# A change to a kernel

A Trainium2 kernel in raw Bass. Each change is traced through the code before it is run; then its result is given, and at the end why.

## The inputs

From the reference program:

~~~python
kernel_name = 'mk_flamingo_gated_d1_seqx_r8_b656b7'
~~~

The reference program's inputs, by name, type and shape:

~~~text
x: float32 [32, 100, 256]
ctx_2048: float32 [32, 1444, 256]
g_xattn: float32 [1]
g_ffn: float32 [1]
L0_xattn_Wq: float32 [256, 256]
L0_xattn_bq: float32 [256]
L0_xattn_Wk: float32 [256, 256]
L0_xattn_bk: float32 [256]
L0_xattn_Wv: float32 [256, 256]
L0_xattn_bv: float32 [256]
L0_xattn_Wo: float32 [256, 256]
L0_xattn_bo: float32 [256]
L0_ffn_Wr: float32 [256, 12]
L0_ffn_br: float32 [12]
L0_ffn_w1: float32 [12, 256, 640]
L0_ffn_b1: float32 [12, 640]
L0_ffn_w2: float32 [12, 640, 256]
L0_ffn_b2: float32 [12, 256]
L0_ffn_Wp1: float32 [256, 128]
L0_ffn_bp1: float32 [128]
L0_ffn_Wp2: float32 [128, 1]
L0_ffn_bp2: float32 [1]
~~~

## The kernel

This version passes the check below. Parts that the changes do not touch are left out, as marked.

~~~python
import concourse.bass as bass
from concourse import mybir
from contextlib import ExitStack
F32 = mybir.dt.float32
F32R = mybir.dt.float32r
I32 = mybir.dt.int32
U32 = mybir.dt.uint32
ALU = mybir.AluOpType
ACT = mybir.ActivationFunctionType
AX = mybir.AxisListType
B, SQ, D, T = 32, 100, 256, 1444
NH, HD = 16, 16
KD = D // 128
NT = (T + 127) // 128
TW = [min(128, T - 128 * i) for i in range(NT)]
TPC = 4
NC = NT // TPC
CW = [sum(TW[TPC * j:TPC * j + TPC]) for j in range(NC)]
NP = NH // 2
UH = 4
MAXES = NC * NH
VW = HD + 1
SCALE = 1.0 / float(HD) ** 0.5
EPS = 1e-5
NE, TOPK, FF = 12, 3, 640
FM = FF // 128
RT = 256
TILES = (B * SQ * TOPK + NE * (RT - 1)) // RT
REGION = B * SQ + RT
XW = D + NE + 1
SLOTS = TOPK * B * SQ
NCMP = (B * SQ + RT - 1) // RT
AT_MAX, AT_NEG, AT_SCORE, AT_PV, AT_POST = 8, 20, 22, 23, 35
FIRST, LAST = -8, NT * (B - 1) + 48
PROBS = 6
SMALL = {-3: "xq", -2: "qt", 20: "nm", 35: "ut", 36: "at", 37: "o", 39: "xt", 40: "lg", 44: "px"}
CONST_SLOT = 3
def batch_at(g, offset):
    return (g - offset) // NT if (g - offset) % NT == 0 and 0 <= g - offset < NT * B else None
def tile_at(g, offset):
    return divmod(g - offset, NT) if 0 <= g - offset < NT * B else (None, None)
def small_jobs(g):
    jobs = [(kind, batch_at(g, at)) for at, kind in SMALL.items() if batch_at(g, at) is not None]
    jobs.sort(key=lambda job: job[0] != "nm")
    return jobs + [("const", 0)] * (g == CONST_SLOT)
SMALL_NO = {job: n for n, job in enumerate(job for g in range(FIRST, LAST) for job in small_jobs(g))}
def wait(eng, sem, value):
    if not isinstance(value, int) or value > 0:
        eng.wait_ge(sem, value)
def program(nc, x, ctxT, g_xattn, g_ffn, wqT, bq, wkT, bk, wvT, bv, woT, bo, wr, br,
            w1, b1, w2, b2, wp1, bp1, wp2, bp2, out):
    xs = nc.dram_tensor("rows_by_expert", [NE * REGION, XW], F32, kind="Internal").ap()
    ys = nc.dram_tensor("results_by_token", [1 + SLOTS + TILES * RT, D], F32, kind="Internal").ap()
    x1s = nc.dram_tensor("after_attention", [B, SQ, D], F32, kind="Internal").ap()
    qd = nc.dram_tensor("queries", [2, 32, 2 * KD, 4, SQ], F32, kind="Internal").ap()
    with ExitStack() as ctx:
        counts = ctx.enter_context(nc.sbuf_tensor("counts", [SQ, 2 * NE], F32))
        attention(nc, x, ctxT, g_xattn, wqT, bq, wkT, bk, wvT, bv, woT, bo, wr, br,
                  xs, x1s, qd, counts)
        experts(nc, xs, ys, x1s, counts, g_ffn, w1, b1, w2, b2, wp1, bp1, wp2, bp2, out)
def attention(nc, x, ctxT, g_xattn, wqT, bq, wkT, bk, wvT, bv, woT, bo, wr, br,
              xs, x1s, qd, counts):
    with ExitStack() as ctx:
        def sb(name, shape, dt=F32):
            return ctx.enter_context(nc.sbuf_tensor(name, shape, dt))
        def pb(name, shape):
            return ctx.enter_context(nc.psum_tensor(name, shape, F32))
        def sem(name):
            return ctx.enter_context(nc.semaphore(name))
        w_qo = sb("w_qo", [128, 2, KD, D])
        w_hi = sb("w_hi", [128, 2, KD, D], F32R)
        w_lo = sb("w_lo", [128, 2, KD, D], F32R)
# ... lines 73 to 81 left out
        tri = sb("tri", [SQ, SQ])
        ones = sb("ones", [SQ, SQ])
        lower = sb("lower", [SQ, NE, NE])
        kth = sb("kth", [SQ, TOPK, NE])
        base = sb("base", [SQ, NE])
        slots_i = sb("slots_i", [SQ, TOPK, NE], I32)
        slots = sb("slots", [SQ, TOPK, NE])
        slot_of = sb("slot_of", [SQ, TOPK, NE])
        half = sb("half", [SQ, 1])
        eps = sb("eps", [SQ, 1])
        zero = sb("zero_col", [128, 1])
        ctx_raw = sb("ctx_raw", [128, KD, 128 * TPC])
        ctx_hi = sb("ctx_hi", [128, KD, T], F32R)
        ctx_lo = sb("ctx_lo", [128, KD, T], F32R)
        k_hi = sb("k_hi", [128, KD, 128 * TPC], F32R)
        k_lo = sb("k_lo", [128, KD, 128 * TPC], F32R)
        k_stack = [sb(f"k_stack{p}", [97, NP, T], F32R) for p in range(2)]
        q_stack = [sb(f"q_stack{p}", [97, NP, 2 * SQ], F32R) for p in range(3)]
        v_ones = [sb(f"v_ones{p}", [128, NT, NH, VW]) for p in range(2)]
        w_kv = v_ones[1][:].rearrange("p t h v -> p (t h v)")[:, 0:2 * KD * D].rearrange(
            "p (i k o) -> p i k o", i=2, k=KD)
        probs = sb("probs", [128, PROBS, UH * SQ])
        x_in = sb("x_in", [SQ, D])
        stats1 = sb("stats1", [SQ, 6])
# ... lines 106 to 108 left out
        q_hl = sb("q_hl", [128, 2, KD, SQ], F32R)
        max_part = [sb(f"max_part{p}", [SQ, NH, NC]) for p in range(2)]
        neg_max = sb("neg_max", [SQ, NH])
        neg_max_rows = sb("neg_max_rows", [NH, SQ], F32R)
        pv_out = sb("pv_out", [128, 4 * SQ])
        bv_wide = pv_out[:, 0:KD * SQ].rearrange("p (k s) -> p k s", k=KD)
# ... lines 115 to 142 left out
        v_ps = pb("v_ps", [128, 512])
        k_ps = pb("k_ps", [128, 512])
        small_ps = pb("small_ps", [128, 512])
        pv_ps = pb("pv_ps", [128, 512])
        kv_in = sem("kv_in")
        weights_in = sem("weights_in")
        const_ready = sem("const_ready")
        split_w = sem("split_w")
# ... lines 151 to 156 left out
        ones_rows = sem("ones_rows")
        ctx_in = sem("ctx_in")
        ctx_hi_ready = sem("ctx_hi_ready")
        ctx_split = sem("ctx_split")
        v_done = sem("v_done")
        v_read = sem("v_read")
# ... lines 163 to 181 left out
        exp_done = sem("exp_done")
        pv_done = sem("pv_done")
        pv_read = sem("pv_read")
        res_loaded = sem("res_loaded")
# ... lines 186 to 194 left out
        chosen_ready = sem("chosen_ready")
        row_ready = sem("row_ready")
        counted = sem("counted")
        scattered = sem("scattered")
        dve_own = sem("dve_own")
        pool_own = sem("pool_own")
        N_WEIGHTS, N_CONST = 9, 8 + NE + TOPK
        k0 = [128 * TPC * j for j in range(NC)]
        block = ctx.enter_context(nc.Block())
        @block.sync
        def _(sp):
            def load_ctx(c):
                b, j = divmod(c, NC)
                wait(sp, ctx_split, c)
                sp.dma_start(ctx_raw[:, :, 0:CW[j]], ctxT[b][:, :, k0[j]:k0[j] + CW[j]]).then_inc(ctx_in, 16)
            sp.dma_start(w_kv[:, 1], wvT).then_inc(kv_in, 16)
            sp.dma_start(w_kv[:, 0], wkT).then_inc(kv_in, 16)
# ... lines 212 to 222 left out
            for g in range(FIRST, LAST):
                b = batch_at(g, 20)
                if b is not None:
                    wait(sp, small_read, SMALL_NO["nm", b] + 1)
                    sp.dma_start(q_stack[b % 3][96:97, :, :].rearrange("p j c -> p (j c)").bitcast(F32),
                                 neg_max_rows[:].bitcast(F32)).then_inc(max_row_in, 16)
                b = batch_at(g, 0)
                if b is not None:
                    wait(sp, small_read, SMALL_NO["qt", b] + 1)
                    wait(sp, q_stacked, 16 * 6 * b)
                    for q in range(4):
                        sp.dma_start(qd[b % 2, :, :, q, :], q_hl[32 * q:32 * q + 32].rearrange(
                            "p i o s -> p (i o) s").bitcast(F32)).then_inc(q_written, 16)
                b = batch_at(g, 1)
                if b is not None:
                    wait(sp, q_written, 16 * 4 * (b + 1))
                    wait(sp, score_done, NT * UH * (b - 2))
                    if b == 0:
                        sp.wait_ge(stack_ready, 1)
                    for part, i in ((0, 0), (1, 1), (2, 0)):
                        for e in range(2):
                            sp.dma_start(
                                q_stack[b % 3][32 * part + HD * e:32 * part + HD * e + HD, :,
                                               SQ * e:SQ * e + SQ].bitcast(F32),
                                qd[b % 2, HD * e:HD * e + HD, KD * i:KD * i + KD].rearrange("d o q s -> d (o q) s")
                            ).then_inc(q_stacked, 16)
                for j in range(NC):
                    b = batch_at(g, 4 * j + 2)
                    if b is not None:
                        wait(sp, k_read, 2 * (NC * b + j + 1))
                        wait(sp, score_done, UH * (NT * (b - 2) + TPC * (j + 1)))
                        for q in range(4):
                            for part, src in ((0, k_hi), (1, k_hi), (2, k_lo)):
                                sp.dma_start(
                                    k_stack[b % 2][32 * part:32 * part + 32, q::4, k0[j]:k0[j] + CW[j]].bitcast(F32),
                                    src[32 * q:32 * q + 32, :, 0:CW[j]].bitcast(F32)).then_inc(k_stacked[j], 16)
                for j in range(NC):
                    b = batch_at(g, 4 * j - 7)
                    if b is not None and NC * b + j + 1 < NC * B:
                        load_ctx(NC * b + j + 1)
                b = batch_at(g, -1)
                if b is not None and b + 1 < B:
                    wait(sp, small_done, SMALL_NO["xq", b] + 1)
                    sp.dma_start(x_in[:], x[b + 1]).then_inc(x_loaded, 16)
# ... lines 267 to 277 left out
        def _(pool):
            pool.memset(zero[:], 0.0).then_inc(const_ready, 1)
            pool.memset(ident[:], 0.0).then_inc(pool_setup, 1)
            pool.wait_ge(pool_setup, 1)
            pool.affine_select(out=ident[:], in_=ident[:], compare_op=ALU.not_equal, fill=1.0, base=0,
                               pattern=[[-1, 128]], channel_multiplier=1).then_inc(const_ready, 1)
            pool.memset(half[:], -0.5).then_inc(const_ready, 1)
            pool.memset(eps[:], EPS).then_inc(const_ready, 1)
            pool.wait_ge(const_ready, 4)
            def constants():
                pool.memset(tri[:], 1.0).then_inc(pool_setup, 1)
                pool.memset(lower[:], 1.0).then_inc(pool_setup, 1)
                pool.memset(ones[:], 1.0).then_inc(const_ready, 1)
                pool.wait_ge(pool_setup, 3)
                pool.affine_select(out=tri[:], in_=tri[:], compare_op=ALU.is_gt, fill=0.0, base=0,
                                   pattern=[[1, SQ]], channel_multiplier=-1).then_inc(const_ready, 1)
                pool.affine_select(out=lower[:], in_=lower[:], compare_op=ALU.is_gt, fill=0.0, base=0,
                                   pattern=[[1, NE], [-1, NE]], channel_multiplier=0).then_inc(const_ready, 1)
                for e in range(NE):
                    pool.memset(base[:, e:e + 1], float(e * REGION)).then_inc(const_ready, 1)
                for k in range(TOPK):
                    pool.memset(kth[:, k, :], float(k)).then_inc(const_ready, 1)
                pool.iota(slots_i[:], pattern=[[B * SQ, TOPK], [0, NE]], base=1,
                          channel_multiplier=1).then_inc(const_ready, 1)
                pool.memset(counts[:], 0.0).then_inc(counted, 1)
                pool.wait_ge(counted, 1)
            def split(c):
                b, j = divmod(c, NC)
                wait(pool, ctx_in, 16 * (c + 1))
                wait(pool, v_done, NT * (b - 1) + TPC * (j + 1))
                a = (slice(None), slice(None), slice(k0[j], k0[j] + CW[j]))
                pool.tensor_tensor(ctx_hi[a], ctx_raw[:, :, 0:CW[j]],
                                   zero[:].unsqueeze(2).broadcast_to([128, KD, CW[j]]),
                                   ALU.add).then_inc(ctx_hi_ready, 1)
                wait(pool, ctx_hi_ready, c + 1)
                pool.tensor_tensor(ctx_lo[a], ctx_raw[:, :, 0:CW[j]], ctx_hi[a].bitcast(F32),
                                   ALU.subtract).then_inc(ctx_split, 1)
            n_own = [0]
            def inv_std(mv, rstd, ready):
                pool.tensor_tensor(rstd[:, 1:2], mv[:, 1:2], eps[:], ALU.add).then_inc(pool_own, 1)
                n_own[0] += 1
                pool.wait_ge(pool_own, n_own[0])
                pool.tensor_tensor(rstd[:, 0:1], rstd[:, 1:2], half[:], ALU.pow).then_inc(ready, 1)
            for g in range(FIRST, LAST):
                for j in range(NC):
                    b = batch_at(g, 4 * j - 8)
                    if b is not None:
                        split(NC * b + j)
                if g == FIRST + 1:
                    constants()
                if g in (1, 2):
                    wait(pool, ctx_split, NC)
                    wait(pool, ones_rows, g - 1)
                    pool.memset(k_stack[g - 1][96:97, :, :].bitcast(F32), 1.0).then_inc(ones_rows, 1)
                    wait(pool, ones_rows, g)
                b = batch_at(g, -5)
                if b is not None:
                    wait(pool, mv1_ready, b + 1)
                    inv_std(mv1, rstd1, rstd1_ready)
                b = batch_at(g, 29)
                if b is not None:
# ... lines 339 to 346 left out
                if b is not None:
                    wait(pool, row_ready, b + 1)
                    pool.tensor_tensor(counts[:], counts[:], chosen[:], ALU.add).then_inc(counted, 1)
                    for k in range(TOPK):
                        pool.indirect_dma_start(
                            out=xs, out_offset=bass.IndirectOffsetOnAxis(ap=row_of[:, k:k + 1], axis=0),
                            in_=x_row[:], in_offset=None).then_inc(scattered, 16)
            pool.wait_ge(counted, B + 1)
            pool.wait_ge(scattered, 16 * TOPK * B)
        @block.scalar
        def _(act):
            act.wait_ge(weights_in, 16 * N_WEIGHTS)
            act.activation(gate[:], gate_raw[:], ACT.Tanh).then_inc(gate_ready, 1)
            def exps(g, u):
                b, i = tile_at(g, AT_SCORE)
                if b is None:
                    return
                n, tw = UH * (NT * b + i) + u, TW[i]
                wait(act, score_done, n + 1)
                wait(act, pv_done, (n - PROBS) // UH + 1)
                act.activation(probs[0:tw, n % PROBS, :], score_ps[n % 2][0:tw, 0:UH * SQ],
                               ACT.Exp, scale=SCALE).then_inc(exp_done, 1)
            for g in range(FIRST, LAST):
                b = batch_at(g, AT_POST)
                if b is not None:
                    wait(act, pv_done, NT * (b + 1))
                    act.activation(pv_out[:], pv_ps[:, 0:4 * SQ], ACT.Copy).then_inc(pv_read, 1)
                exps(g, 0)
                b = batch_at(g, -2)
                if b is not None:
                    wait(act, small_done, SMALL_NO["xq", b] + 1)
                    act.activation(xT_q[:].rearrange("p k s -> p (k s)"), small_ps[:, 0:KD * SQ],
                                   ACT.Copy).then_inc(small_read, 1)
                b = batch_at(g, 37)
                if b is not None:
                    wait(act, small_done, SMALL_NO["at", b] + 1)
                    act.activation(headsT[:].rearrange("p k s -> p (k s)"), small_ps[:, 0:KD * SQ],
                                   ACT.Copy).then_inc(small_read, 1)
                b = batch_at(g, 40)
                if b is not None:
                    wait(act, small_done, SMALL_NO["xt", b] + 1)
                    act.activation(xnT[:].rearrange("p k s -> p (k s)"), small_ps[:, 0:KD * SQ],
                                   ACT.Copy).then_inc(small_read, 1)
                b, i = tile_at(g, 0)
                if b is not None:
                    wait(act, v_done, NT * b + i + 1)
                    if b == 0 and i == 0:
                        act.wait_ge(split_w, 1)
                    wait(act, pv_done, NT * (b - 2) + i + 1)
                    act.activation(v_ones[b % 2][0:TW[i], i, :, 0:HD],
                                   v_ps[0:TW[i], 0:D].rearrange("p (h d) -> p h d", h=NH),
                                   ACT.Copy).then_inc(v_read, 1)
                b = batch_at(g, 20)
                if b is not None:
                    wait(act, small_done, SMALL_NO["nm", b] + 1)
                    wait(act, max_row_in, 16 * b)
                    act.activation(neg_max_rows[:], small_ps[0:NH, 0:SQ], ACT.Copy).then_inc(small_read, 1)
                exps(g, 1)
                b = batch_at(g, -1)
                if b is not None:
                    wait(act, small_done, SMALL_NO["qt", b] + 1)
                    wait(act, q_written, 16 * 4 * b)
                    for o in range(KD):
                        act.activation(q_hl[:, 0, o, :], small_ps[:, o * SQ:o * SQ + SQ], ACT.Identity,
                                       bias=bq_c[:, o:o + 1]).then_inc(q_hi_ready, 1)
                exps(g, 2)
                for j in range(NC):
                    for o in range(KD):
                        b = batch_at(g, 4 * j + o)
                        if b is not None:
                            wait(act, k_done, KD * (NC * b + j) + o + 1)
                            if o == 0 and NC * b + j > 0:
                                b_of, j_of = divmod(NC * b + j - 1, NC)
                                act.wait_ge(k_stacked[j_of], 16 * 12 * (b_of + 1))
                            act.activation(k_hi[:, o, 0:CW[j]], k_ps[:, 0:CW[j]], ACT.Identity,
                                           bias=bk_c[:, o:o + 1]).then_inc(k_hi_ready, 1)
                exps(g, 3)
                b = batch_at(g, 41)
                if b is not None:
                    wait(act, logits_ready, b + 1)
                    act.activation(pexp[:], logits[:], ACT.Exp, bias=small[:, 0:1],
                                   accum_out=small[:, 1:2]).then_inc(pexp_ready, 1)
                b = batch_at(g, 44)
# ... lines 430 to 434 left out
        def _(dve):
            own = [0]
            def link(ins):
                own[0] += 1
                ins.then_inc(setup, 1)
                dve.wait_ge(setup, own[0])
            dve.memset(pv_ps[:], 0.0).then_inc(setup, 1)
            for p in range(3):
                dve.memset(q_stack[p][:].bitcast(F32), 0.0).then_inc(setup, 1)
# ... lines 444 to 456 left out
            dve.sem_inc(stack_ready, 1)
            dve.wait_ge(weights_in, 16 * N_WEIGHTS)
            link(dve.tensor_copy(bv_wide[:, 0, :], bv_c[:, 0:1].broadcast_to([128, SQ])))
            dve.tensor_copy(bv_wide[:, 1, :], bv_c[:, 1:2].broadcast_to([128, SQ])).then_inc(bias_ready, 1)
            n_chain = [0]
            def maxes(g, c):
                b, s = tile_at(g, AT_MAX)
                if b is None:
                    return
                m, j, h = MAXES * b + UH * s + c, s // TPC, UH * (s % TPC) + c
                wait(dve, max_done, m + 1)
                dve.tensor_reduce(max_part[b % 2][:, h, j:j + 1], max_ps[m % 2][0:SQ, 0:CW[j]], AX.X,
                                  ALU.max).then_inc(max_read, 1)
            def then_chain(ins):
                n_chain[0] += 1
                ins.then_inc(dve_own, 1)
            def after_chain():
                dve.wait_ge(dve_own, n_chain[0])
            p_other = pr[:].unsqueeze(1).broadcast_to([SQ, NE, NE])
            p_self = pr[:].unsqueeze(2).broadcast_to([SQ, NE, NE])
            for g in range(FIRST, LAST):
                b = batch_at(g, AT_NEG)
                if b is not None:
# ... lines 480 to 482 left out
                    dve.tensor_reduce(neg_max[:], max_part[b % 2][:], AX.X, ALU.max,
                                      negate=True).then_inc(neg_max_ready, 1)
                maxes(g, 0)
                b = batch_at(g, 36)
# ... lines 487 to 514 left out
                if b is not None:
# ... lines 516 to 519 left out
                    dve.tensor_tensor(picked[:], onehot[:], pr[:].unsqueeze(1).broadcast_to(
                        [SQ, TOPK, NE]), ALU.mult).then_inc(chosen_ready, 1)
                b = batch_at(g, 45)
                if b is not None:
# ... lines 524 to 547 left out
                if b is not None:
                    wait(dve, rstd2_ready, b + 1)
                    wait(dve, mv2_ready, b + 1)
                    wait(dve, scattered, 16 * TOPK * b)
                    dve.tensor_scalar(xn, x1[:], mv2[:, 0:1], rstd2[:, 0:1], ALU.subtract,
                                      ALU.mult).then_inc(xn_ready, 1)
                b = batch_at(g, 41)
                if b is not None:
                    wait(dve, small_read, SMALL_NO["lg", b] + 1)
                    dve.tensor_reduce(small[:, 0:1], logits[:], AX.X, ALU.max,
                                      negate=True).then_inc(logits_ready, 1)
                b = batch_at(g, 42)
                if b is not None:
# ... lines 561 to 602 left out
                if b is not None:
                    after_chain()
                    then_chain(dve.tensor_tensor(picked[:], onehot[:], ew[:].unsqueeze(2).broadcast_to(
                        [SQ, TOPK, NE]), ALU.mult))
                b = batch_at(g, 46)
                if b is not None:
                    after_chain()
                    then_chain(dve.tensor_reduce(route[:], picked[:], AX.X, ALU.add))
                maxes(g, 3)
                for j in range(NC):
                    for o in range(KD):
                        b = batch_at(g, 4 * j + o)
                        if b is not None:
                            wait(dve, k_hi_ready, KD * (NC * b + j) + o + 1)
                            dve.scalar_tensor_tensor(k_lo[:, o, 0:CW[j]], k_ps[:, 0:CW[j]], bk_c[:, o:o + 1],
                                                     k_hi[:, o, 0:CW[j]].bitcast(F32), ALU.add,
                                                     ALU.subtract).then_inc(k_read, 1)
                if g == CONST_SLOT + 1:
# ... lines 621 to 625 left out
                    dve.tensor_scalar(const_row[:], const_row[:], gate[0:SQ], None,
                                      ALU.mult).then_inc(const_row_ready, 1)
                    dve.wait_ge(const_ready, N_CONST)
                    then_chain(dve.tensor_copy(slots[:], slots_i[:]))
                b = batch_at(g, -6)
# ... lines 631 to 659 left out
        def _(pe):
            def scores(g, u):
                b, i = tile_at(g, AT_SCORE)
                if b is None:
                    return
                n = UH * (NT * b + i) + u
                if i == 0 and u == 0:
                    wait(pe, max_row_in, 16 * (b + 1))
                    if b < 2:
                        pe.wait_ge(ones_rows, b + 1)
                wait(pe, exp_done, n + 1 - 2)
                for p in range(2):
                    ins = pe.matmul(score_ps[n % 2][0:TW[i], 2 * SQ * p:2 * SQ * (p + 1)],
                                    k_stack[b % 2][:, 2 * u + p, 128 * i:128 * i + TW[i]],
                                    q_stack[b % 3][:, 2 * u + p, :], start=True, stop=True)
                ins.then_inc(score_done, 1)
            def maxes(g, c):
                b, s = tile_at(g, AT_MAX)
                if b is None:
                    return
                m, j, h = MAXES * b + UH * s + c, s // TPC, UH * (s % TPC) + c
                if s == 0 and c == 0:
                    wait(pe, q_stacked, 16 * 6 * (b + 1))
                if s % TPC == 0 and c == 0:
                    wait(pe, k_stacked[j], 16 * 12 * (b + 1))
                wait(pe, max_read, m + 1 - 2)
                pe.matmul(max_ps[m % 2][0:SQ, 0:CW[j]],
                          q_stack[b % 3][0:96, h // 2, SQ * (h % 2):SQ * (h % 2) + SQ],
                          k_stack[b % 2][0:96, h // 2, k0[j]:k0[j] + CW[j]],
                          start=True, stop=True).then_inc(max_done, 1)
            def values(g):
                b, i = tile_at(g, 0)
                if b is None:
                    return
                tw, keys = TW[i], slice(128 * i, 128 * i + TW[i])
                if i % TPC == 0:
                    wait(pe, ctx_split, NC * b + i // TPC + 1)
                if b == 0 and i == 0:
                    pe.wait_ge(split_w, 1)
                wait(pe, v_read, NT * b + i)
                for k in range(KD):
                    for p, (w, c) in enumerate(((w_hi, ctx_hi), (w_lo, ctx_hi), (w_hi, ctx_lo))):
                        ins = pe.matmul(v_ps[0:tw, 0:D], c[:, k, keys], w[:, 1, k, :],
                                        start=(k == 0 and p == 0), stop=(k == KD - 1 and p == 2))
                ins.then_inc(v_done, 1)
            def keys_of(g):
                for j in range(NC):
                    for o in range(KD):
                        b = batch_at(g, 4 * j + o)
                        if b is None:
                            continue
                        wait(pe, k_read, KD * (NC * b + j) + o)
                        keys = slice(k0[j], k0[j] + CW[j])
                        for k in range(KD):
                            for p, (w, c) in enumerate(((w_hi, ctx_hi), (w_hi, ctx_lo), (w_lo, ctx_hi))):
                                ins = pe.matmul(k_ps[:, 0:CW[j]], w[:, 0, k, 128 * o:128 * o + 128], c[:, k, keys],
                                                start=(k == 0 and p == 0), stop=(k == KD - 1 and p == 2))
                        ins.then_inc(k_done, 1)
            def times_v(g):
                b, i = tile_at(g, AT_PV)
                if b is None:
                    return
                wait(pe, exp_done, UH * (NT * b + i + 1))
                if i == 0:
                    wait(pe, v_read, NT * (b + 1))
                    wait(pe, pv_read, b)
                for u in range(4):
                    n = UH * (NT * b + i) + u
                    for h in range(UH):
                        ins = pe.matmul(pv_ps[32 * h:32 * h + VW, u * SQ:u * SQ + SQ],
                                        v_ones[b % 2][:, i, UH * u + h, :],
                                        probs[:, n % PROBS, h * SQ:h * SQ + SQ],
                                        start=(i == 0 and u == 0), stop=(i == NT - 1), skip_group_check=True)
                ins.then_inc(pv_done, 1)
            def small_job(kind, b):
                wait(pe, small_read, SMALL_NO[kind, b])
                bank = small_ps
                if kind == "xq":
                    wait(pe, xln_ready, b + 1)
                    if b == 0:
                        pe.wait_ge(const_ready, 4)
                    for k in range(KD):
                        ins = pe.transpose(bank[:, k * SQ:k * SQ + SQ], x_in[:, 128 * k:128 * k + 128],
                                           ident[0:SQ, 0:SQ])
                if kind == "qt":
                    if b == 0:
                        pe.wait_ge(weights_in, 16 * N_WEIGHTS)
                    for o in range(KD):
                        for k in range(KD):
                            ins = pe.matmul(bank[:, o * SQ:o * SQ + SQ], w_qo[:, 0, k, 128 * o:128 * o + 128],
                                            xT_q[:, k, :], start=(k == 0), stop=(k == KD - 1))
                if kind == "const":
                    wait(pe, bias_ready, 1)
                    for k in range(KD):
                        ins = pe.matmul(bank[0:SQ, 0:D], bv_wide[:, k, :], w_qo[:, 1, k, :],
                                        start=(k == 0), stop=(k == KD - 1))
                if kind == "nm":
                    wait(pe, neg_max_ready, b + 1)
                    ins = pe.transpose(bank[0:NH, 0:SQ], neg_max[:], ident[0:SQ, 0:SQ])
                if kind == "ut":
                    wait(pe, pv_read, b + 1)
                    for u in range(4):
                        ins = pe.transpose(bank[0:SQ, 128 * u:128 * u + 128], pv_out[:, u * SQ:u * SQ + SQ],
                                           ident[:])
                if kind == "at":
                    for k in range(KD):
                        ins = pe.transpose(bank[:, k * SQ:k * SQ + SQ], heads[:, 128 * k:128 * k + 128],
                                           ident[0:SQ, 0:SQ])
                if kind == "o":
                    for k in range(KD):
                        ins = pe.matmul(bank[0:SQ, 0:D], headsT[:, k, :], w_qo[:, 1, k, :],
                                        start=(k == 0), stop=(k == KD - 1))
                if kind == "xt":
                    wait(pe, xn_ready, b + 1)
                    for k in range(KD):
                        ins = pe.transpose(bank[:, k * SQ:k * SQ + SQ], xn[:, 128 * k:128 * k + 128],
                                           ident[0:SQ, 0:SQ])
                if kind == "lg":
                    for k in range(KD):
                        ins = pe.matmul(bank[0:SQ, 0:NE], xnT[:, k, :], wr_sb[:, k, :],
                                        start=(k == 0), stop=(k == KD - 1))
                if kind == "px":
                    wait(pe, chosen_ready, b + 1)
                    wait(pe, counted, b + 1)
                    if b == 0:
                        pe.wait_ge(const_ready, N_CONST)
                    pe.matmul(bank[0:SQ, 0:NE], tri[:], chosen[:, 0:NE], start=True, stop=False)
                    ins = pe.matmul(bank[0:SQ, 0:NE], ones[:], counts[:, 0:NE], start=False, stop=True)
                ins.then_inc(small_done, 1)
            for g in range(FIRST, LAST):
                scores(g, 0)
                maxes(g, 0)
                values(g)
                for kind, b in small_jobs(g):
                    if kind == "nm":
                        small_job(kind, b)
                scores(g, 1)
                maxes(g, 1)
                times_v(g)
                scores(g, 2)
                maxes(g, 2)
                keys_of(g)
                scores(g, 3)
                maxes(g, 3)
                for kind, b in small_jobs(g):
                    if kind != "nm":
                        small_job(kind, b)
def experts(nc, xs, ys, x1s, counts, g_ffn, w1, b1, w2, b2, wp1, bp1, wp2, bp2, out):
    with ExitStack() as ctx:
        expert_tiles(nc, xs, ys, counts, w1, b1, w2, b2)
        combine(nc, ys, x1s, g_ffn, wp1, bp1, wp2, bp2, out)
def expert_tiles(nc, xs, ys, counts, w1, b1, w2, b2):
    with ExitStack() as ctx:
        def sb(name, shape, dt=F32):
            return ctx.enter_context(nc.sbuf_tensor(name, shape, dt))
        def pb(name, shape):
            return ctx.enter_context(nc.psum_tensor(name, shape, F32))
        def sem(name):
            return ctx.enter_context(nc.semaphore(name))
        RB, AHEAD, OUT = RT // 128, 4, 3
        ident = sb("ident2", [128, 128])
        ones = sb("ones2", [SQ, 128])
# ... lines 822 to 880 left out
        def turns(eng, turn):
            for t in range(TILES + 1):
                turn(t, t % 2, t // 2)
        def on(t):
            return 0 <= t < TILES
        def nth(s, par, d=0):
            return s + (par + d) // 2 + 1
        block = ctx.enter_context(nc.Block())
        @block.gpsimd
        def _(pool):
            pool.memset(ident[:], 0.0).then_inc(own, 1)
            pool.memset(zero[:], 0.0).then_inc(always, 1)
            pool.memset(ones[:], 1.0).then_inc(consts, 1)
            pool.memset(zeros_e[:], 0.0).then_inc(consts, 1)
            pool.iota(tile_no_i[:], pattern=[[1, TILES]], base=0, channel_multiplier=0).then_inc(consts, 1)
# ... lines 896 to 902 left out
            def turn(t, par, s):
                if on(t - 1):
                    pool.wait_ge(always, 1)
                    for r in range(RB):
                        pool.wait_ge(y_read, RB * (t - 1) + r + 1)
                        pool.indirect_dma_start(
                            out=ys, out_offset=bass.IndirectOffsetOnAxis(
                                ap=slot[(t - 1) % AHEAD][:, r:r + 1], axis=0),
                            in_=y_t[(t - 1) % OUT][:, r, :], in_offset=None).then_inc(y_stored[(t - 1) % OUT], 16)
# ... lines 912 to 924 left out
            def load_rows(t):
                row = sp.value_load(table[0:1, bass.ds(t + TILES, 1)], min_val=0, max_val=NE * REGION - RT)
                wait(sp, xT_done, t - AHEAD + 1)
                wait(sp, slot_ready, t - AHEAD + 1)
                sp.wait_ge(always, 1)
                sp.dma_start(x_t[t % AHEAD][:], xs[bass.ds(row, RT), :].rearrange("(r p) d -> p r d", p=128)
                             ).then_inc(x_in[t % AHEAD], 16)
            def load_weights(t, par):
                expert = sp.value_load(table[0:1, bass.ds(t, 1)], min_val=0, max_val=NE - 1)
                wait(sp, h_done, FM * (t - 1))
                sp.wait_ge(always, 1)
                sp.dma_start(w1_raw[par][:], w1[expert]).then_inc(w1_in[par], 16)
                wait(sp, h_relu, FM * (t - 1))
                sp.wait_ge(always, 1)
                sp.dma_start(b1_c[par][:], b1[expert]).then_inc(b1_in[par], 16)
                wait(sp, y_done, RB * (t - 1))
                sp.wait_ge(always, 1)
                sp.dma_start(w2_raw[par][:], w2[expert]).then_inc(w2_in[par], 16)
            def turn(t, par, s):
                if on(t + AHEAD - 1):
                    load_rows(t + AHEAD - 1)
                if on(t + 2):
                    load_weights(t + 2, par)
# ... lines 948 to 954 left out
        def _(act):
            def load_b2(t, par):
                expert = act.value_load(table[0:1, bass.ds(t, 1)], min_val=0, max_val=NE - 1)
                act.dma_start(b2_b[par][:], b2[expert].partition_broadcast(128)).then_inc(b2_in[par], 16)
            def x_copy(t):
                wait(act, h_done, FM * t)
                act.activation(xT[:].rearrange("p k t -> p (k t)"), xT_ps[:], ACT.Copy).then_inc(xT_ready, 1)
            act.wait_ge(table_ready, 1)
            load_b2(0, 0)
# ... lines 964 to 984 left out
            def link(ins):
                n_own[0] += 1
                ins.then_inc(own, 1)
                dve.wait_ge(own, n_own[0])
            def wide(ap, shape, axis):
                return ap.unsqueeze(axis).broadcast_to(shape)
# ... lines 991 to 1021 left out
            def places(t):
                column = dve.value_load(table[0:1, bass.ds(t + 2 * TILES, 1)], min_val=0, max_val=NE)
                wait(dve, x_in[t % AHEAD], 16 * (t // AHEAD + 1))
                wait(dve, slot_ready, t)
                of_rows = x_t[t % AHEAD][:, :, bass.ds(column + D, 1)].rearrange("p r o -> p (r o)")
                dve.scalar_tensor_tensor(no_slot[:], of_rows, 0.0, spare[:, bass.ds(t * RB, RB)],
                                         ALU.is_equal, ALU.mult).then_inc(no_slot_ready, 1)
                wait(dve, no_slot_ready, t + 1)
                if t >= AHEAD:
                    dve.wait_ge(y_stored[(t - AHEAD) % OUT], 16 * RB * ((t - AHEAD) // OUT + 1))
                dve.tensor_tensor(slot[t % AHEAD][:], no_slot[:], of_rows, ALU.add).then_inc(slot_ready, 1)
# ... lines 1033 to 1051 left out
        def _(pe):
            pe.wait_ge(consts, 7)
            pe.matmul(y_ps[0][:, 0:2 * NE], ones[:], counts[:], start=True, stop=True).then_inc(totals_done, 1)
            def transpose_x(t):
                wait(pe, x_in[t % AHEAD], 16 * (t // AHEAD + 1))
                wait(pe, xT_ready, t)
                for k in range(KD):
                    for r in range(RB):
                        ins = pe.transpose(xT_ps[:, k * RT + 128 * r:k * RT + 128 * r + 128],
                                           x_t[t % AHEAD][:, r, 128 * k:128 * k + 128], ident[:])
                ins.then_inc(xT_done, 1)
# ... lines 1063 to 1087 left out
def combine(nc, ys, x1s, g_ffn, wp1, bp1, wp2, bp2, out):
    with ExitStack() as ctx:
        def sb(name, shape, dt=F32):
            return ctx.enter_context(nc.sbuf_tensor(name, shape, dt))
        def pb(name, shape):
            return ctx.enter_context(nc.psum_tensor(name, shape, F32))
        def sem(name):
            return ctx.enter_context(nc.semaphore(name))
        PART = 4
# ... lines 1097 to 1099 left out
        ones = sb("ones3", [SQ, SQ])
# ... lines 1101 to 1148 left out
        def _(pool):
            pool.memset(ones[:], 1.0).then_inc(consts, 1)
        @block.vector
        def _(dve):
            n_own = [0]
            def link(ins):
                n_own[0] += 1
                ins.then_inc(own, 1)
                dve.wait_ge(own, n_own[0])
            for i in range(B // PART):
                part = slice(PART * i, PART * (i + 1))
                dve.wait_ge(y_in[i], 16 * TOPK)
                dve.tensor_tensor(mixed[:, part], y[:, 0, part], y[:, 1, part], ALU.add).then_inc(two_added, 1)
                dve.wait_ge(two_added, i + 1)
# ... lines 1163 to 1175 left out
        def _(pe):
            pe.wait_ge(consts, 1)
            pe.wait_ge(loaded, 16 * 5)
            for b in range(B):
                pe.wait_ge(mixed_ready, b // PART + 1)
                for k in range(KD):
                    last = pe.matmul(pool_ps[:, k, b:b + 1], mixed[:, b, 128 * k:128 * k + 128], ones[:, 0:1],
                                     start=True, stop=True)
            last.then_inc(pooled_done, 1)
            pe.wait_ge(act_done, 2)
            for k in range(KD):
                last = pe.matmul(mlp_ps[:, 0:B], wp1_sb[:, k, :], pooled[:, k, :], start=(k == 0), stop=(k == KD - 1))
            last.then_inc(pe_done, 1)
            pe.wait_ge(act_done, 3)
            pe.matmul(phi_ps[0:1, 0:B], wp2_c[:], hidden[:], start=True, stop=True).then_inc(pe_done, 1)
            pe.wait_ge(phi_ready, 1)
            pe.matmul(factor_ps[0:SQ, 0:B], ones[0:1, :], phi[:, 4, :], start=True, stop=True).then_inc(pe_done, 1)
        @block.scalar
        def _(act):
            act.wait_ge(loaded, 16 * 5)
            act.activation(gate[:], gate_raw[:], ACT.Tanh).then_inc(act_done, 1)
            act.wait_ge(pooled_done, 1)
            act.activation(pooled[:], pool_ps[:], ACT.Copy, scale=1.0 / SQ).then_inc(act_done, 1)
            act.wait_ge(pe_done, 1)
            act.activation(hidden[:], mlp_ps[:, 0:B], ACT.Relu, bias=bp1_c[:]).then_inc(act_done, 1)
            act.wait_ge(pe_done, 2)
            act.activation(phi[:, 3, :], phi_ps[0:1, 0:B], ACT.Identity, bias=bp2_c[:]).then_inc(phi_in, 1)
            act.wait_ge(phi_in, 1)
            act.activation(phi[:, 0, :], phi[:, 3, :], ACT.Exp, scale=-1.0).then_inc(act_done, 1)
def kernel(**inputs):
# ... lines 1206 to 1208 left out
    def halves(a):
        return a.reshape(-1, 128, a.shape[-1]).transpose(1, 0, 2)
# ... lines 1211 to 1230 left out
    args = [nc.dram_tensor(k, v.shape, F32, kind="ExternalInput").ap() for k, v in arrays.items()]
    names = [k[3:] for k in arrays]
    out = nc.dram_tensor("out", [B, SQ, D], F32, kind="ExternalOutput").ap()
# ... lines 1234 to 1237 left out
~~~

## The check

Each version is built for the chip and then run in the instruction-level simulator with its race detector on. The run must end, and the outputs must be finite and agree with the reference within bounds. A version can fail by a data race, a semaphore race, a deadlock, NaN or inf, wrong values, a read of memory that it has not written, or a refusal by the build. The simulator fills memory that was never written with NaN and refuses most reads of bytes that still belong to an earlier tile.

## Change 1, to the kernel above

~~~diff
--- before.py
+++ after.py
@@ -32,7 +32,7 @@
 NCMP = (B * SQ + RT - 1) // RT
 AT_MAX, AT_NEG, AT_SCORE, AT_PV, AT_POST = 8, 20, 22, 23, 35
 FIRST, LAST = -8, NT * (B - 1) + 48
-PROBS = 6
+PROBS = 10
 SMALL = {-3: "xq", -2: "qt", 20: "nm", 35: "ut", 36: "at", 37: "o", 39: "xt", 40: "lg", 44: "px"}
 CONST_SLOT = 3
 def batch_at(g, offset):
@@ -91,8 +91,8 @@
         eps = sb("eps", [SQ, 1])
         zero = sb("zero_col", [128, 1])
         ctx_raw = sb("ctx_raw", [128, KD, 128 * TPC])
-        ctx_hi = sb("ctx_hi", [128, KD, T], F32R)
-        ctx_lo = sb("ctx_lo", [128, KD, T], F32R)
+        ctx_hi = sb("ctx_hi", [128, 2, KD, 128 * TPC], F32R)
+        ctx_lo = sb("ctx_lo", [128, 2, KD, 128 * TPC], F32R)
         k_hi = sb("k_hi", [128, KD, 128 * TPC], F32R)
         k_lo = sb("k_lo", [128, KD, 128 * TPC], F32R)
         k_stack = [sb(f"k_stack{p}", [97, NP, T], F32R) for p in range(2)]
@@ -257,7 +257,7 @@
                                     k_stack[b % 2][32 * part:32 * part + 32, q::4, k0[j]:k0[j] + CW[j]].bitcast(F32),
                                     src[32 * q:32 * q + 32, :, 0:CW[j]].bitcast(F32)).then_inc(k_stacked[j], 16)
                 for j in range(NC):
-                    b = batch_at(g, 4 * j - 7)
+                    b = batch_at(g, 4 * j - 3)
                     if b is not None and NC * b + j + 1 < NC * B:
                         load_ctx(NC * b + j + 1)
                 b = batch_at(g, -1)
@@ -304,8 +304,8 @@
             def split(c):
                 b, j = divmod(c, NC)
                 wait(pool, ctx_in, 16 * (c + 1))
-                wait(pool, v_done, NT * (b - 1) + TPC * (j + 1))
-                a = (slice(None), slice(None), slice(k0[j], k0[j] + CW[j]))
+                wait(pool, v_done, TPC * (c - 1))
+                a = (slice(None), c % 2, slice(None), slice(0, CW[j]))
                 pool.tensor_tensor(ctx_hi[a], ctx_raw[:, :, 0:CW[j]],
                                    zero[:].unsqueeze(2).broadcast_to([128, KD, CW[j]]),
                                    ALU.add).then_inc(ctx_hi_ready, 1)
@@ -320,7 +320,7 @@
                 pool.tensor_tensor(rstd[:, 0:1], rstd[:, 1:2], half[:], ALU.pow).then_inc(ready, 1)
             for g in range(FIRST, LAST):
                 for j in range(NC):
-                    b = batch_at(g, 4 * j - 8)
+                    b = batch_at(g, 4 * j - 4)
                     if b is not None:
                         split(NC * b + j)
                 if g == FIRST + 1:
@@ -363,13 +363,13 @@
                     return
                 n, tw = UH * (NT * b + i) + u, TW[i]
                 wait(act, score_done, n + 1)
-                wait(act, pv_done, (n - PROBS) // UH + 1)
+                wait(act, pv_done, (n - PROBS) // (2 * UH) + 1)
                 act.activation(probs[0:tw, n % PROBS, :], score_ps[n % 2][0:tw, 0:UH * SQ],
                                ACT.Exp, scale=SCALE).then_inc(exp_done, 1)
             for g in range(FIRST, LAST):
                 b = batch_at(g, AT_POST)
                 if b is not None:
-                    wait(act, pv_done, NT * (b + 1))
+                    wait(act, pv_done, NT // 2 * (b + 1))
                     act.activation(pv_out[:], pv_ps[:, 0:4 * SQ], ACT.Copy).then_inc(pv_read, 1)
                 exps(g, 0)
                 b = batch_at(g, -2)
@@ -387,15 +387,6 @@
                     wait(act, small_done, SMALL_NO["xt", b] + 1)
                     act.activation(xnT[:].rearrange("p k s -> p (k s)"), small_ps[:, 0:KD * SQ],
                                    ACT.Copy).then_inc(small_read, 1)
-                b, i = tile_at(g, 0)
-                if b is not None:
-                    wait(act, v_done, NT * b + i + 1)
-                    if b == 0 and i == 0:
-                        act.wait_ge(split_w, 1)
-                    wait(act, pv_done, NT * (b - 2) + i + 1)
-                    act.activation(v_ones[b % 2][0:TW[i], i, :, 0:HD],
-                                   v_ps[0:TW[i], 0:D].rearrange("p (h d) -> p h d", h=NH),
-                                   ACT.Copy).then_inc(v_read, 1)
                 b = batch_at(g, 20)
                 if b is not None:
                     wait(act, small_done, SMALL_NO["nm", b] + 1)
@@ -409,10 +400,9 @@
                     for o in range(KD):
                         act.activation(q_hl[:, 0, o, :], small_ps[:, o * SQ:o * SQ + SQ], ACT.Identity,
                                        bias=bq_c[:, o:o + 1]).then_inc(q_hi_ready, 1)
-                exps(g, 2)
                 for j in range(NC):
                     for o in range(KD):
-                        b = batch_at(g, 4 * j + o)
+                        b = batch_at(g, 4 * j + 2 * o - 1)
                         if b is not None:
                             wait(act, k_done, KD * (NC * b + j) + o + 1)
                             if o == 0 and NC * b + j > 0:
@@ -420,6 +410,16 @@
                                 act.wait_ge(k_stacked[j_of], 16 * 12 * (b_of + 1))
                             act.activation(k_hi[:, o, 0:CW[j]], k_ps[:, 0:CW[j]], ACT.Identity,
                                            bias=bk_c[:, o:o + 1]).then_inc(k_hi_ready, 1)
+                exps(g, 2)
+                b, i = tile_at(g, 0)
+                if b is not None:
+                    wait(act, v_done, NT * b + i + 1)
+                    if b == 0 and i == 0:
+                        act.wait_ge(split_w, 1)
+                    wait(act, pv_done, NT // 2 * (b - 2) + i // 2 + 1)
+                    act.activation(v_ones[b % 2][0:TW[i], i, :, 0:HD],
+                                   v_ps[0:TW[i], 0:D].rearrange("p (h d) -> p h d", h=NH),
+                                   ACT.Copy).then_inc(v_read, 1)
                 exps(g, 3)
                 b = batch_at(g, 41)
                 if b is not None:
@@ -611,7 +611,7 @@
                 maxes(g, 3)
                 for j in range(NC):
                     for o in range(KD):
-                        b = batch_at(g, 4 * j + o)
+                        b = batch_at(g, 4 * j + 2 * o - 1)
                         if b is not None:
                             wait(dve, k_hi_ready, KD * (NC * b + j) + o + 1)
                             dve.scalar_tensor_tensor(k_lo[:, o, 0:CW[j]], k_ps[:, 0:CW[j]], bk_c[:, o:o + 1],
@@ -687,49 +687,50 @@
                           q_stack[b % 3][0:96, h // 2, SQ * (h % 2):SQ * (h % 2) + SQ],
                           k_stack[b % 2][0:96, h // 2, k0[j]:k0[j] + CW[j]],
                           start=True, stop=True).then_inc(max_done, 1)
-            def values(g):
+            def values(g, k):
                 b, i = tile_at(g, 0)
                 if b is None:
                     return
-                tw, keys = TW[i], slice(128 * i, 128 * i + TW[i])
-                if i % TPC == 0:
-                    wait(pe, ctx_split, NC * b + i // TPC + 1)
-                if b == 0 and i == 0:
-                    pe.wait_ge(split_w, 1)
-                wait(pe, v_read, NT * b + i)
-                for k in range(KD):
-                    for p, (w, c) in enumerate(((w_hi, ctx_hi), (w_lo, ctx_hi), (w_hi, ctx_lo))):
-                        ins = pe.matmul(v_ps[0:tw, 0:D], c[:, k, keys], w[:, 1, k, :],
-                                        start=(k == 0 and p == 0), stop=(k == KD - 1 and p == 2))
-                ins.then_inc(v_done, 1)
+                tw, keys = TW[i], slice(128 * (i % TPC), 128 * (i % TPC) + TW[i])
+                if k == 0:
+                    wait(pe, v_read, NT * b + i)
+                for p, (w, c) in enumerate(((w_hi, ctx_hi), (w_lo, ctx_hi), (w_hi, ctx_lo))):
+                    ins = pe.matmul(v_ps[0:tw, 0:D], c[:, (NC * b + i // TPC) % 2, k, keys], w[:, 1, k, :],
+                                    start=(k == 0 and p == 0), stop=(k == KD - 1 and p == 2))
+                if k == KD - 1:
+                    ins.then_inc(v_done, 1)
             def keys_of(g):
                 for j in range(NC):
                     for o in range(KD):
-                        b = batch_at(g, 4 * j + o)
+                        b = batch_at(g, 4 * j + 2 * o - 1)
                         if b is None:
                             continue
                         wait(pe, k_read, KD * (NC * b + j) + o)
-                        keys = slice(k0[j], k0[j] + CW[j])
+                        if b == 0 and j == 0:
+                            pe.wait_ge(split_w, 1)
+                        wait(pe, ctx_split, NC * b + j + 1)
                         for k in range(KD):
                             for p, (w, c) in enumerate(((w_hi, ctx_hi), (w_hi, ctx_lo), (w_lo, ctx_hi))):
-                                ins = pe.matmul(k_ps[:, 0:CW[j]], w[:, 0, k, 128 * o:128 * o + 128], c[:, k, keys],
+                                ins = pe.matmul(k_ps[:, 0:CW[j]], w[:, 0, k, 128 * o:128 * o + 128],
+                                                c[:, (NC * b + j) % 2, k, 0:CW[j]],
                                                 start=(k == 0 and p == 0), stop=(k == KD - 1 and p == 2))
                         ins.then_inc(k_done, 1)
             def times_v(g):
-                b, i = tile_at(g, AT_PV)
-                if b is None:
+                b, last = tile_at(g, AT_PV)
+                if b is None or last % 2 == 0:
                     return
-                wait(pe, exp_done, UH * (NT * b + i + 1))
-                if i == 0:
+                wait(pe, exp_done, UH * (NT * b + last + 1))
+                if last == 1:
                     wait(pe, v_read, NT * (b + 1))
                     wait(pe, pv_read, b)
-                for u in range(4):
-                    n = UH * (NT * b + i) + u
-                    for h in range(UH):
-                        ins = pe.matmul(pv_ps[32 * h:32 * h + VW, u * SQ:u * SQ + SQ],
-                                        v_ones[b % 2][:, i, UH * u + h, :],
-                                        probs[:, n % PROBS, h * SQ:h * SQ + SQ],
-                                        start=(i == 0 and u == 0), stop=(i == NT - 1), skip_group_check=True)
+                for i in (last - 1, last):
+                    for u in range(4):
+                        n = UH * (NT * b + i) + u
+                        for h in range(UH):
+                            ins = pe.matmul(pv_ps[32 * h:32 * h + VW, u * SQ:u * SQ + SQ],
+                                            v_ones[b % 2][:, i, UH * u + h, :],
+                                            probs[:, n % PROBS, h * SQ:h * SQ + SQ],
+                                            start=(i == 0 and u == 0), stop=(i == NT - 1), skip_group_check=True)
                 ins.then_inc(pv_done, 1)
             def small_job(kind, b):
                 wait(pe, small_read, SMALL_NO[kind, b])
@@ -789,16 +790,17 @@
             for g in range(FIRST, LAST):
                 scores(g, 0)
                 maxes(g, 0)
-                values(g)
+                values(g, 0)
                 for kind, b in small_jobs(g):
                     if kind == "nm":
                         small_job(kind, b)
                 scores(g, 1)
                 maxes(g, 1)
+                keys_of(g)
                 times_v(g)
                 scores(g, 2)
                 maxes(g, 2)
-                keys_of(g)
+                values(g, 1)
                 scores(g, 3)
                 maxes(g, 3)
                 for kind, b in small_jobs(g):
~~~

### Trace

1. The hunks, in order.
- `PROBS` 6→10: depth of `probs` (SBUF, 128 partitions).
- `ctx_hi`/`ctx_lo`: from `[128, KD, T]` to `[128, 2, KD, 512]`, two chunk slots.
- SP: the load of chunk c+1 moves from offset `4*j - 7` to `4*j - 3`.
- `split`: the `v_done` threshold becomes `TPC*(c-1)`; the index uses `c % 2`.
- Pool loop: splits move from `4*j - 8` to `4*j - 4`.
- ACT: `pv_done` thresholds are halved (exps, post, v copy); the v copy moves after `exps(g, 2)`; the k_hi copy moves before it, at `4*j + 2*o - 1`.
- DVE: k_lo uses the same new offset.
- PE: `values` is split in two halves by k and loses its `ctx_split` and `split_w` waits; `keys_of` gains them; `times_v` handles tile pairs with one increment; the loop order changes.

2. Constants: NT = 1571//128 = 12, TW = eleven of 128 and one of 36, NC = 3, CW = 512, 512, 420, KD = 2. SBUF per partition: each ctx tensor goes from 2·1444·4 = 11552 to 2·2·512·4 = 8192 bytes, so the pair falls by 6720. `probs` grows by 4·400·4 = 6400. The net is 320 bytes less, so the allocation shrinks.

3. Does `probs` slot reuse hold with pair counting? Score n reuses the slot of n-10, which lies in tile pair (n-10)//8. `(n - PROBS) // (2 * UH) + 1` asks for that pair's increment. n = 9 gives 0, n = 10 gives 1, n = 18 gives 2. For b = 31, i = 11, u = 3, n = 1535: 1525//8+1 = 191, and the pair of 1525 is number 190, counted as 191. Correct.
Could the pairing block? With last = 2p+1, `times_v` comes after scores of tile 2p+2, u = 1, so n = 8p+9; its exp needs pair (8p-1)//8 = p-1, already issued. `times_v` itself needs exps below 8p+8; the greatest of these, n = 8p+7, needs (8p-3)//8 = p-1. No cycle here.

4. Are the 36-row slots safe? Tile 11 of batch 0 has n = 44..47, slots 4..7, each filled on 128 rows by earlier tiles of the batch. Later slots likewise hold finite rows. The PE reads all 128 rows as before, and the slots are initialised by real writes before that read.

5. Post and v copies. The final pair of batch b is issued at g = 12b+34, before post at 12b+35; the threshold is 6(b+1). The v copy for tile i reuses the buffer of batch b-2 and asks for 6(b-2)+i//2+1, exactly the pair containing tile i. Both counts agree with one increment per pair.

6. Context slots. Chunk c overwrites chunk c-2, and `wait(pool, v_done, TPC * (c - 1))` needs all value tiles through chunk c-2. Do key matmuls on that chunk also finish first? They are issued at g = 4(c-2)-1 and 4(c-2)+1, while the last value tile is at 4(c-2)+3. The Trainium skill's TensorE page says MATMULs start and complete in program order, so that last `v_done` covers the key reads as well.
Write before read: `keys_of` for chunk c at g = 4c-1 waits `ctx_split` ≥ c+1, and the first value tile comes at g = 4c on the same queue. The first key at g = -1 also takes `split_w`, which covers the values' dropped wait.

7. Key pipeline. k_hi on ACT and k_lo on DVE use the same offsets as PE: -1, 1, 3, 5, 7, 9. PE asks `k_read` ≥ 2c+o. SP stacks chunk c at g = 4c+2, after o = 1 at 4c+1; ACT's next overwrite at 4c+3 waits `k_stacked` of that chunk. `v_ps` stays open from `values(g, 0)` to `values(g, 1)`, but the work between goes to `k_ps`, `score_ps`, `max_ps`, `small_ps` and `pv_ps`, so no other `start` clears its bits. The copy waits for `v_done`, attached only to k = 1.

8. Context load and split timing for the first chunks. Old pool trips: split(0) at g = -8, split(1) at g = -4, split(2) at g = 0. New pool trips from `batch_at(g, 4 * j - 4)`: split(0) at g = -4, split(1) at g = 0, split(2) at g = 4. SP loads chunk 1 at g = -3 after `ctx_split` ≥ 1 and chunk 2 at g = 1 after `ctx_split` ≥ 2. These fit each other.

9. Does anything else on Pool depend on the old timing? The loop keeps
`if g in (1, 2):`
`    wait(pool, ctx_split, NC)`.
NC is 3. `ctx_split` rises once per chunk, on the subtract in `split`: `ALU.subtract).then_inc(ctx_split, 1)`. By old g = 1 Pool had issued splits 0, 1, 2, so 3 was reachable. In the new version Pool has issued splits 0 and 1 by g = 1, so the semaphore ends at 2.

10. Can another increment supply the third? SP's `wait(sp, ctx_split, c)` and PE's threshold `NC * b + j + 1` both treat the value as the number of chunks split, so an extra increment would break those counts. The third belongs to split(2), which lies on the same Pool instruction stream at g = 4, behind the wait at g = 1. Pool is waiting for its own later instruction, whatever the other engines do.

11. Spread of the stall. PE runs on to g = 7, where `keys_of` for chunk 2 waits `ctx_split` ≥ 3 and stops. ACT and DVE stop behind its missing `k_done` and subsequent work. The ones row memset, `ones_rows` and later splits never occur. Nothing ends the attention block.

12. Does a fault come before that? The printed trips up to g = 7 show ordered reads and writes in steps 3 to 8, shapes remain inside `[.., 512]`, and no new operand type or PSUM access by Pool appears. The setup around `split_w` is partly left out, yet the Pool stall does not rest on it. The forecast is a deadlock, certain on every schedule: Pool at g = 1 waits for a count of 3 that only its own g = 4 split can complete.

Verdict before the run: it deadlocks (chance of passing: 2 in 100).

### Result

The version deadlocked.

~~~text
DeadlockException: Deadlock detected!
simulate(): machine quiescent with 30 timeline(s) still parked — deadlock:
  core 0 I-10399: parked on SemWait { wait: SyncWait { sync_type: semaphore, id: 117, ant_name: Some("k_hi_ready"), wait_mode: sem_ge_imm, wait_value: Some(5), wait_reg: None }, receive_overhead_ns: 7 }
  core 0 I-16430: parked on SemWait { wait: SyncWait { sync_type: semaphore, id: 113, ant_name: Some("ctx_split"), wait_mode: sem_ge_imm, wait_value: Some(3), wait_reg: None }, receive_overhead_ns: 29 }
[cut]
~~~

## Trying a fix

Steps 9 and 10 found this. The parked `ctx_split` wait for 3 is that count, whichever of its waiters I-16430 is; `k_hi_ready` 5 is DVE at chunk 2. Moving the memsets four trips, like the splits, keeps the whole wait, whereas lowering NC would weaken it.

~~~diff
--- before.py
+++ after.py
@@ -326,9 +326,9 @@
                 if g == FIRST + 1:
                     constants()
-                if g in (1, 2):
+                if g in (5, 6):
                     wait(pool, ctx_split, NC)
-                    wait(pool, ones_rows, g - 1)
-                    pool.memset(k_stack[g - 1][96:97, :, :].bitcast(F32), 1.0).then_inc(ones_rows, 1)
-                    wait(pool, ones_rows, g)
+                    wait(pool, ones_rows, g - 5)
+                    pool.memset(k_stack[g - 5][96:97, :, :].bitcast(F32), 1.0).then_inc(ones_rows, 1)
+                    wait(pool, ones_rows, g - 4)
                 b = batch_at(g, -5)
                 if b is not None:
~~~

Split(2) at g = 4 now precedes the wait at g = 5. It needs `v_done` 4, supplied by the tiles of g = 0 to 3, and chunk 2, loaded at SP's g = 1. The ones rows still precede scores at g = 20 and 32, and stacking touches only partitions 0 to 95. The remaining risk is a left-out line that depends on the old timing or on the old `pv_done` counts. Chance of passing: 88 in 100.

The patched version passed the check.

The run confirms that the block at g = 5 and 6 clears the stall, and the check found nothing, printed or left out, that depended on its old trips; the patched version was not run on a chip. The patch cures the fault and keeps the whole change. It gives up only the early ones rows, now four trips later. The text of the try gives two trips wrongly: `AT_SCORE` is 22, so the scores of batches 0 and 1 begin at g = 22 and 34, not at 20 and 32, and the ones rows still precede them. A threshold of 2 at g = 1 would also break the cycle, but no run tested that.

## Why change 1 failed

The rule comes from the code: a wait cannot be met by an increment that stands later in its own instruction stream. Before the change, `split` for chunk 2 stood at g = 0, one trip ahead of the block `if g in (1, 2):`, and that order alone protected the wait. A chip would hang too, as the Trainium skill's page on debugging hangs lists unsatisfiable waits as a cause; not run there.

The trace in hindsight. The forecast was right, by the real cause. Steps 9 and 10 decided it, and both hold. Step 11 leaves out that SP also parks, at g = 5 in `load_ctx(3)`, but its PE stop at g = 7 agrees with the message. The failing run alone does not show what lies behind the stall. The patched version keeps the halved `pv_done` counts, the two context slots and the split `values`, so its pass supports steps 3 to 8 in the simulator only. Step 12 mentions left-out `split_w` setup but does not rest on it. No second fault showed.

To carry over. When a producer is moved to later trips of an unrolled loop, recount every wait on its semaphore in the same engine's stream, including one-time setup blocks that the change leaves untouched.
